# Record-table prefill with distinct row indices for empty records, and a new home for the zero operand of the scans and the second table's fill

A Trainium2 kernel in raw Bass, reviewed for correctness before it was run.

## The reference

~~~python
import numpy as np
import jax
import jax.numpy as jnp
def _softmax(x, axis=-1):
    return jax.nn.softmax(x, axis=axis)
def _gelu(x):
    return jax.nn.gelu(x, approximate=True)
def _silu(x):
    return jax.nn.silu(x)
def _sigmoid(x):
    return jax.nn.sigmoid(x)
def _layernorm(x, axis=-1, eps=1e-05):
    m = jnp.mean(x, axis=axis, keepdims=True)
    v = jnp.var(x, axis=axis, keepdims=True)
    return (x - m) / jnp.sqrt(v + eps)
def _scatter_add(tgt, idx, src, axis=0):
    return tgt.at[idx].add(src)
def _segment_sum(src, seg, n):
    return jax.ops.segment_sum(src, seg, n)
kernel_name = 'mk_gnn_preln_d4_gnn_r16_819a9d'
def setup_inputs(seed: int=0):
    np.random.seed(seed)
    _w = jnp.asarray
    def _rec_inputs():
        import jax
        import jax.numpy as jnp
        _gk = jax.random.key(seed)
        x = -0.0001006 + 1 * jax.random.normal(jax.random.fold_in(_gk, 1), (6250, 96), jnp.float32)
        src = jax.random.randint(jax.random.fold_in(_gk, 2), (100000,), 0, 6250, jnp.int32)
        dst = jnp.minimum((6250 * jax.random.uniform(jax.random.fold_in(_gk, 3), (100000,)) ** 2.0).astype(jnp.int32), 99999)
        _o = jnp.argsort(dst, stable=True)
        src = src[_o]
        dst = dst[_o]
        edge_attr_32 = 0.000196303 + 1.00016 * jax.random.normal(jax.random.fold_in(_gk, 12), (100000, 32), jnp.float32)
        edge_type_8 = jax.random.randint(jax.random.fold_in(_gk, 14), (100000,), 0, 8, jnp.int32)
        return (x, src, dst, edge_attr_32, edge_type_8)
    x, src, dst, edge_attr_32, edge_type_8 = _rec_inputs()
    def _L0_gnn_setup():
        import jax, jax.numpy as jnp
        import numpy as np
        N_NODES = 3125
        N_EDGES = 50000
        IN_DIM = 96
        OUT_DIM = 96
        EDGE_DIM = 32
        BN_EPS = 1e-05
        key = jax.random.key(seed)
        ks = jax.random.split(key, 12)
        x = jax.random.normal(ks[0], (N_NODES, IN_DIM), dtype=jnp.float32)
        edge_index = jax.random.randint(ks[1], (2, N_EDGES), 0, N_NODES, dtype=jnp.int64)
        edge_attr = jax.random.normal(ks[2], (N_EDGES, EDGE_DIM), dtype=jnp.float32)
        We = jax.random.normal(ks[3], (EDGE_DIM, IN_DIM), dtype=jnp.float32) / np.sqrt(EDGE_DIM)
        be = jnp.zeros((IN_DIM,), dtype=jnp.float32)
        W1 = jax.random.normal(ks[4], (IN_DIM, OUT_DIM), dtype=jnp.float32) / np.sqrt(IN_DIM)
        b1 = jnp.zeros((OUT_DIM,), dtype=jnp.float32)
        W2 = jax.random.normal(ks[5], (OUT_DIM, OUT_DIM), dtype=jnp.float32) / np.sqrt(OUT_DIM)
        b2 = jnp.zeros((OUT_DIM,), dtype=jnp.float32)
        gamma = jnp.ones((OUT_DIM,), dtype=jnp.float32)
        beta = jnp.zeros((OUT_DIM,), dtype=jnp.float32)
        return {'x': x, 'edge_index': edge_index, 'edge_attr': edge_attr, 'We': We, 'be': be, 'W1': W1, 'b1': b1, 'W2': W2, 'b2': b2, 'gamma': gamma, 'beta': beta}
    _L0_gnn_all = _L0_gnn_setup()
    _L0_gnn_in = {k: v for k, v in _L0_gnn_all.items() if k in ('We', 'be', 'W1', 'b1', 'W2', 'b2', 'gamma', 'beta')}
    del _L0_gnn_all
    def _L1_gnn_setup():
        import jax, jax.numpy as jnp
        import numpy as np
        N_NODES = 3125
        def gcn_conv(x, src, dst, W, b, n):
            ones = jnp.ones(src.shape[0], dtype=x.dtype)
            deg = jax.ops.segment_sum(ones, dst, num_segments=n) + jnp.asarray(1.0, x.dtype)
            dinv = jax.lax.rsqrt(deg)
            h = x @ W
            norm = dinv[src] * dinv[dst]
            msg = h[src] * norm[:, None]
            out = jax.ops.segment_sum(msg, dst, num_segments=n)
            out = out + h * (dinv * dinv)[:, None] + b
            return out
        key = jax.random.key(seed)
        ks = jax.random.split(key, 9)
        C, D_T = (96, 384)
        E = 50000
        x = jax.random.normal(ks[0], (N_NODES, C), dtype=jnp.float32)
        edge_index = jax.random.randint(ks[1], (2, E), 0, N_NODES, dtype=jnp.int64)
        t_emb = jax.random.normal(ks[2], (1, D_T), dtype=jnp.float32)
        s = 1.0 / np.sqrt(C)
        W1 = jax.random.uniform(ks[3], (C, C), jnp.float32, -s, s)
        b1 = jnp.zeros((C,), jnp.float32)
        W2 = jax.random.uniform(ks[4], (C, C), jnp.float32, -s, s)
        b2 = jnp.zeros((C,), jnp.float32)
        st = 1.0 / np.sqrt(D_T)
        We = jax.random.uniform(ks[5], (D_T, C), jnp.float32, -st, st)
        be = jax.random.uniform(ks[6], (C,), jnp.float32, -st, st)
        return {'x': x, 'edge_index': edge_index, 't_emb': t_emb, 'W1': W1, 'b1': b1, 'W2': W2, 'b2': b2, 'We': We, 'be': be}
    _L1_gnn_all = _L1_gnn_setup()
    _L1_gnn_in = {k: v for k, v in _L1_gnn_all.items() if k in ('t_emb', 'W1', 'b1', 'W2', 'b2', 'We', 'be')}
    del _L1_gnn_all
    def _L2_gnn_setup():
        import jax, jax.numpy as jnp
        import numpy as np
        N_NODES = 3125
        N_EDGES = 50000
        H_DIM = 96
        N_RELS = 8
        N_BASES = 8
        SUBMAT = H_DIM // N_BASES
        N_LAYERS = 2
        key = jax.random.key(seed)
        k1, k2, k3, k4, k5, k6 = jax.random.split(key, 6)
        h = jax.random.normal(k1, (N_NODES, H_DIM), dtype=jnp.float32)
        weights = jax.random.normal(k2, (N_LAYERS, N_RELS, N_BASES, SUBMAT, SUBMAT), dtype=jnp.float32) * 0.1
        loop_w = jax.random.normal(k3, (N_LAYERS, H_DIM, H_DIM), dtype=jnp.float32) * 0.1
        bias = jnp.zeros((N_LAYERS, H_DIM), dtype=jnp.float32)
        src = jax.random.randint(k4, (N_EDGES,), 0, N_NODES, dtype=jnp.int64)
        dst = jax.random.randint(k5, (N_EDGES,), 0, N_NODES, dtype=jnp.int64)
        etype = jax.random.randint(k6, (N_EDGES,), 0, N_RELS, dtype=jnp.int64)
        return {'h': h, 'weights': weights, 'loop_w': loop_w, 'bias': bias, 'src': src, 'dst': dst, 'etype': etype}
    _L2_gnn_all = _L2_gnn_setup()
    _L2_gnn_in = {k: v for k, v in _L2_gnn_all.items() if k in ('weights', 'loop_w', 'bias')}
    del _L2_gnn_all
    def _L3_gnn_setup():
        import jax, jax.numpy as jnp
        import numpy as np
        K = 10
        ALPHA = 0.1
        BETA = 0.9
        N_NODES = 3125
        N_EDGES = 50000
        D_FEAT = 96
        key = jax.random.key(seed)
        k1, k2, k3 = jax.random.split(key, 3)
        x = jax.random.normal(k1, (N_NODES, D_FEAT), dtype=jnp.float32)
        row = jax.random.randint(k2, (N_EDGES,), 0, N_NODES, dtype=jnp.int64)
        col = jax.random.randint(k3, (N_EDGES,), 0, N_NODES, dtype=jnp.int64)
        edge_index = jnp.stack([row, col], axis=0)
        return {'x': x, 'edge_index': edge_index}
    _L3_gnn_all = _L3_gnn_setup()
    _L3_gnn_in = {k: v for k, v in _L3_gnn_all.items() if k in ()}
    del _L3_gnn_all
    return {'x': x, 'src': src, 'dst': dst, 'edge_attr_32': edge_attr_32, 'edge_type_8': edge_type_8, 'L0_gnn_We': _L0_gnn_in['We'], 'L0_gnn_be': _L0_gnn_in['be'], 'L0_gnn_W1': _L0_gnn_in['W1'], 'L0_gnn_b1': _L0_gnn_in['b1'], 'L0_gnn_W2': _L0_gnn_in['W2'], 'L0_gnn_b2': _L0_gnn_in['b2'], 'L0_gnn_gamma': _L0_gnn_in['gamma'], 'L0_gnn_beta': _L0_gnn_in['beta'], 'L1_gnn_t_emb': _L1_gnn_in['t_emb'], 'L1_gnn_W1': _L1_gnn_in['W1'], 'L1_gnn_b1': _L1_gnn_in['b1'], 'L1_gnn_W2': _L1_gnn_in['W2'], 'L1_gnn_b2': _L1_gnn_in['b2'], 'L1_gnn_We': _L1_gnn_in['We'], 'L1_gnn_be': _L1_gnn_in['be'], 'L2_gnn_weights': _L2_gnn_in['weights'], 'L2_gnn_loop_w': _L2_gnn_in['loop_w'], 'L2_gnn_bias': _L2_gnn_in['bias']}
def reference(x, src, dst, edge_attr_32, edge_type_8, L0_gnn_We, L0_gnn_be, L0_gnn_W1, L0_gnn_b1, L0_gnn_W2, L0_gnn_b2, L0_gnn_gamma, L0_gnn_beta, L1_gnn_t_emb, L1_gnn_W1, L1_gnn_b1, L1_gnn_W2, L1_gnn_b2, L1_gnn_We, L1_gnn_be, L2_gnn_weights, L2_gnn_loop_w, L2_gnn_bias):
    import jax
    import jax.numpy as jnp
    def _L0_gnn_ref(x, edge_index, edge_attr, We, be, W1, b1, W2, b2, gamma, beta):
        import jax, jax.numpy as jnp
        import numpy as np
        N_NODES = 3125
        N_EDGES = 50000
        IN_DIM = 96
        OUT_DIM = 96
        EDGE_DIM = 32
        BN_EPS = 1e-05
        src = edge_index[0]
        dst = edge_index[1]
        msg = jax.nn.relu(x[src] + edge_attr @ We + be)
        aggr = jax.ops.segment_sum(msg, dst, num_segments=x.shape[0])
        h = x + aggr
        h = jax.nn.relu(h @ W1 + b1) @ W2 + b2
        mean = jnp.mean(h, axis=0)
        var = jnp.mean(jnp.square(h - mean), axis=0)
        h = (h - mean) * jax.lax.rsqrt(var + BN_EPS) * gamma + beta
        return jax.nn.relu(h)
    def _L1_gnn_ref(x, edge_index, t_emb, W1, b1, W2, b2, We, be):
        import jax, jax.numpy as jnp
        import numpy as np
        N_NODES = 3125
        def gcn_conv(x, src, dst, W, b, n):
            ones = jnp.ones(src.shape[0], dtype=x.dtype)
            deg = jax.ops.segment_sum(ones, dst, num_segments=n) + jnp.asarray(1.0, x.dtype)
            dinv = jax.lax.rsqrt(deg)
            h = x @ W
            norm = dinv[src] * dinv[dst]
            msg = h[src] * norm[:, None]
            out = jax.ops.segment_sum(msg, dst, num_segments=n)
            out = out + h * (dinv * dinv)[:, None] + b
            return out
        src, dst = (edge_index[0], edge_index[1])
        n = x.shape[0]
        h = gcn_conv(x, src, dst, W1, b1, n)
        h = h + jax.nn.silu(t_emb @ We + be)
        h = jax.nn.silu(gcn_conv(h, src, dst, W2, b2, n))
        return x + h
    def _L2_gnn_ref(h, weights, loop_w, bias, src, dst, etype):
        import jax, jax.numpy as jnp
        import numpy as np
        N_NODES = 3125
        N_EDGES = 50000
        H_DIM = 96
        N_RELS = 8
        N_BASES = 8
        SUBMAT = H_DIM // N_BASES
        N_LAYERS = 2
        N, D = h.shape
        L, R, B, S, _ = weights.shape
        E = src.shape[0]
        in_deg = jax.ops.segment_sum(jnp.ones((E,), dtype=h.dtype), dst, num_segments=N)
        node_norm = jnp.where(in_deg > 0, 1.0 / jnp.maximum(in_deg, 1.0), 0.0)
        edge_norm = node_norm[dst][:, None]
        for l in range(L):
            xb = h.reshape(N, B, S)
            transformed = jnp.einsum('nbi,rbio->rnbo', xb, weights[l]).reshape(R, N, D)
            msg = transformed[etype, src] * edge_norm
            agg = jax.ops.segment_sum(msg, dst, num_segments=N)
            h_new = agg + h @ loop_w[l] + bias[l]
            h = jax.nn.relu(h_new) if l < L - 1 else h_new
        return h
    def _L3_gnn_ref(x, edge_index):
        import jax, jax.numpy as jnp
        import numpy as np
        K = 10
        ALPHA = 0.1
        BETA = 0.9
        N_NODES = 3125
        N_EDGES = 50000
        D_FEAT = 96
        n = x.shape[0]
        row, col = (edge_index[0], edge_index[1])
        ones = jnp.ones((edge_index.shape[1],), dtype=x.dtype)
        deg_row = jnp.maximum(jax.ops.segment_sum(ones, row, num_segments=n), 1.0)
        deg_col = jnp.maximum(jax.ops.segment_sum(ones, col, num_segments=n), 1.0)
        w = jax.lax.rsqrt(deg_row[row] * deg_col[col])
        def spmm(feat):
            msg = feat[col] * w[:, None]
            return jax.ops.segment_sum(msg, row, num_segments=n)
        h = x
        out = h
        for _ in range(K):
            out = spmm(out) * BETA + h * ALPHA
        theta = BETA ** K + ALPHA * sum((BETA ** i for i in range(K)))
        return out / jnp.asarray(theta, dtype=x.dtype)
    edge_index = jnp.stack([src, dst])
    h = jnp.maximum(_layernorm(x, axis=-1), 0.0)
    x = x + _L0_gnn_ref(h, edge_index, edge_attr_32, L0_gnn_We, L0_gnn_be, L0_gnn_W1, L0_gnn_b1, L0_gnn_W2, L0_gnn_b2, L0_gnn_gamma, L0_gnn_beta)
    h = jnp.maximum(_layernorm(x, axis=-1), 0.0)
    x = x + _L1_gnn_ref(h, edge_index, L1_gnn_t_emb, L1_gnn_W1, L1_gnn_b1, L1_gnn_W2, L1_gnn_b2, L1_gnn_We, L1_gnn_be)
    h = jnp.maximum(_layernorm(x, axis=-1), 0.0)
    x = x + _L2_gnn_ref(h, L2_gnn_weights, L2_gnn_loop_w, L2_gnn_bias, src, dst, edge_type_8)
    h = jnp.maximum(_layernorm(x, axis=-1), 0.0)
    x = x + _L3_gnn_ref(h, edge_index)
    return x
_drawn_inputs = setup_inputs
def setup_inputs(seed=0):
    import zlib
    import numpy as np
    out = dict(_drawn_inputs(seed))
    spreads = {'L0_gnn_be': (0.0, 0.1),
     'L0_gnn_b1': (0.0, 2.0),
     'L0_gnn_b2': (0.0, 2.0),
     'L0_gnn_gamma': (1.0, 0.2),
     'L0_gnn_beta': (0.0, 0.1),
     'L1_gnn_b1': (0.0, 0.365),
     'L1_gnn_b2': (0.0, 0.1),
     'L2_gnn_bias': (0.0, 0.1)}
    factors = {'L1_gnn_be': 8.0}
    for name, (base, spread) in spreads.items():
        noise = np.random.default_rng([zlib.crc32(name.encode()), seed]).standard_normal(out[name].shape)
        drawn = base * np.exp(spread * noise) if base else spread * noise
        out[name] = jnp.asarray(drawn.astype(out[name].dtype))
    for name, factor in factors.items():
        out[name] = (out[name] * factor).astype(out[name].dtype)
    return out
~~~

## The kernel before

This version passed the check below.

Parts that the change does not touch are left out, as marked.

~~~python
import concourse.bass as bass
from concourse import mybir
from contextlib import ExitStack
F32, I32 = mybir.dt.float32, mybir.dt.int32
F16, BF16, F8 = mybir.dt.float16, mybir.dt.bfloat16, mybir.dt.float8e4
U8, U16 = mybir.dt.uint8, mybir.dt.uint16
ALU, ACT = mybir.AluOpType, mybir.ActivationFunctionType
X = mybir.AxisListType.X
P = 128
N, D, E = 6250, 96, 100000
NB = -(-N // P)
LAST = N - (NB - 1) * P
W = NB * D
ED = 32
RELS, BASES = 8, 8
SUB = D // BASES
T_DIM = 384
STEPS = 10
ALPHA, BETA = 0.1, 0.9
THETA = BETA ** STEPS + ALPHA * sum(BETA ** i for i in range(STEPS))
EC = E // P
ER = E - EC * P
ECP = EC + 1
CH = 71
NCH = EC // CH
assert NCH * CH == EC and NCH % 2 == 1
MC = 11
MCH = EC // MC
RING_S = 4
assert MCH * MC == EC and MCH % RING_S == RING_S - 1
GT = 8
SLOTS = 4
T = 832
assert T >= E // P + NB and T % (GT * SLOTS) == 0
ROUNDS = T // (GT * SLOTS)
PADT = GT
GROUPS = T // GT
RW = 4 + D
RS = D + 1
SW = 2
BANK = 512
CB = BANK // D
NQ = -(-NB // CB)
NT = -(-NB // 4)
PARTS = tuple((lo, min(NB, lo + 4 * CB)) for lo in range(0, NB, 4 * CB))
FIRST = PARTS[0][1]
CONSTS = 13
ZEROS = 80
WEIGHTS = 4 + 2 * (BASES + 2) + 4 + 4 + 4 + 2
SB = 7
SG = NB // SB
KC = 34
KN = ECP // KC
assert KN * KC == ECP and KN % 2 == 1
QC = 4 * MC
QN = EC // QC
QL = ECP - QN * QC
assert QN == 17 and QL == 3 * MC + 1 and QC * SG <= 512
assert SG * SB == NB and SG == 7
GC = SB * P
CELLS = NB * SG
PAIRS = 1152
PER_SLOT = 12
PAIR_RING = 12
HERE = 6
IN_FLIGHT = 3
LAG = 2
PHASES = ((4, 192), (8, 576), (12, T))
WORDS = 64
WORD_ROUNDS = 1 + -(-(T - PHASES[0][1]) // (WORDS * SLOTS))
TAKE = PAIRS // 3
HALF_SLOT = 6
assert E // P + NB + (SG - 1) * NB <= PAIRS and sum(r for r, _ in PHASES) + LAG == ROUNDS
assert (ROUNDS - LAG) * SLOTS * PER_SLOT == PAIRS and CELLS % 2 == 1
assert all(t >= min(T, PER_SLOT * SLOTS * sum(r for r, _ in PHASES[:i + 1])) for i, (_, t) in enumerate(PHASES))
TURNS = -(-NB // 4)
ROWS_A = ROUNDS
MOST = 16
ZS = 64.0
WIDE, TINY = 512.0, 1e-30
# ... lines 81 to 93 left out
def build(nc, x, src, dst, edge_attr_32, edge_type_8, L0_gnn_We, L0_gnn_be, L0_gnn_W1, L0_gnn_b1,
# ... lines 95 to 97 left out
    with ctx:
        ctx.enter_context(nc.allow_non_contiguous_dma("small weights, transposed on the way"))
        def sb(name, shape, dt=F32):
            return ctx.enter_context(nc.sbuf_tensor(name, shape, dt))
        def sem(name):
            return ctx.enter_context(nc.semaphore(name))
        rec_dst = nc.dram_tensor("rec_dst", (P * T, RW), I32).ap()
        rec_src = nc.dram_tensor("rec_src", (P * T, SW), I32).ap()
        table = nc.dram_tensor("node_table", (P * NB, D), F32).ap()
        table_rel = nc.dram_tensor("relation_table", (P * NB * RELS, D), F32).ap()
        table_rows = table.rearrange("(p b) f -> p (b f)", p=P)
        table_rel_rows = table_rel.rearrange("(p b r) f -> p b (r f)", p=P, b=NB)
        block_dram = nc.dram_tensor("target_blocks", (SG * P, P), BF16).ap()
        counts = nc.dram_tensor("edge_counts", (SG, P, NB * GC), U8).ap()
        counts_T = nc.dram_tensor("edge_counts_T", (SG, P, NB * GC), U8).ap()
        cell_dram = nc.dram_tensor("pairs_at_cell_end", (NB, SG), I32).ap()
        rec_dst_rows = rec_dst.rearrange("(p t) w -> p (t w)", p=P)
        rec_src_rows = rec_src.rearrange("(p t) w -> p (t w)", p=P)
        xs = sb("x_residual", [P, W])
        h = sb("h", [P, W])
# ... lines 118 to 121 left out
        hT = hT_whole[0:D, :]
        tile_rows = sb("table_rows_of_tiles", [P, 2 * T], I32)
        row_src, row_rel = tile_rows[:, 0:T], tile_rows[:, T:2 * T]
        src_col = sb("source_column", [P, T])
        by_src = tile_rows[:, :].rearrange("p (t w) -> p t w", w=SW)
        loc_dst = sb("place_of_target", [P, T])
        tiles_dst = sb("block_of_tile_dst", [1, T + 2 * PADT], I32)
        record_row = sb("record_row", [P, ECP], I32)
        srow, rrow, dloc = tile_rows[:, 0:ECP], tile_rows[:, ECP:2 * ECP], loc_dst[:, 0:ECP]
        drow = tile_rows[:, 0:ECP]
# ... lines 132 to 134 left out
        def work(k, dt=F32):
# ... lines 136 to 138 left out
            return v.bitcast(dt) if dt != F32 else v
        assert 6 * ECP <= W and 2 * ECP <= NB * P
        ints = {"src": work(0, I32), "dst": work(1, I32), "type": work(2, I32)}
        blk = {"src": work(3), "dst": work(4)}
        cum, eq, pos_f = work(5), work(6, I32), work(7)
        zero_row = acc[:, 0:ECP]
        blk_d, blk_s, grp = halves(tab, 4301, ECP), halves(tab, ECP, ECP), halves(tab, ECP + 391, ECP)
        of_group = halves(tab, 2 * ECP, ECP * SG).rearrange("p (c g) -> p c g", g=SG)
        assert 2 * ECP + ECP * SG // 2 <= 4301 and 4301 + ECP // 2 <= W and 391 * 2 == ECP
        rows = sb("rows", [P, SLOTS, GT, RS])
        flat = rows[:, :, :, :].rearrange("p s t w -> p (s t w)")
        low, high = flat[:, 0:ECP].bitcast(I32), flat[:, ECP:2 * ECP].bitcast(I32)
        low_t, high_t = hT_whole[:, 0:ECP].bitcast(I32), hT_whole[:, ECP:2 * ECP].bitcast(I32)
        cell_counts = hT_whole[0:NB, 0:SG * ECP].rearrange("p (g c) -> p g c", g=SG)
        ends_hi = halves(acc, 0, SG * ECP)[0:NB, :].rearrange("p (g c) -> p g c", g=SG)
        ends_lo = halves(flat, 0, SG * ECP)[0:NB, :].rearrange("p (g c) -> p g c", g=SG)
        block_T = halves(hT_whole, 0, QC * P)
        same = [halves(hT_whole, QC * P // 2 + i * BANK // 2, BANK) for i in range(3)]
        at_sel = QC * P // 2 + 3 * BANK // 2
        picked = hT_whole[:, at_sel:at_sel + QC * SG].rearrange("p (c g) -> p c g", g=SG)
        place_f = hT_whole[:, at_sel + QC * SG:at_sel + QC * (SG + 1)]
        place_i = hT_whole[:, at_sel + QC * (SG + 1):at_sel + QC * (SG + 2)].bitcast(I32)
        place_h = hT_whole[:, at_sel + QC * (SG + 2):at_sel + QC * (SG + 3)].bitcast(I32)
        assert SG * ECP <= NB * P and at_sel + QC * (SG + 3) <= NB * P
        onehot = sb("onehot", [P, 2, GT * P])
        degree_rows = onehot[0:TURNS, 0, 0:BANK]
        idx_st = sb("staged_rows", [P, SLOTS, GT], I32)
        rec_in = sb("records_in", [P, SLOTS, GT, RW], I32)
        rec_flat = rec_in[:, :, :, :].rearrange("p s t w -> p (s t w)").bitcast(F32)
        ea_in = rec_flat[:, 0:RING_S * MC * ED].rearrange("p (s w) -> p s w", s=RING_S)
        ZW = RW * T // ZEROS
        zeros = rec_flat[:, RING_S * MC * ED:RING_S * MC * ED + ZW]
        block_rows = halves(rec_flat, RING_S * MC * ED + ZW, SG * P)
        assert ZW * ZEROS == RW * T and ZW >= ECP and RING_S * MC * ED + ZW + SG * P // 2 <= SLOTS * GT * RW
        STAGE = 4736
        stage_flat = sb("staged_records", [P, STAGE])
        stage = stage_flat[:, 0:RING_S * MC * RW].bitcast(I32).rearrange("p (s c w) -> p s c w", s=RING_S, c=MC)
        stage_src = stage_flat[:, 0:2 * CH * SW].bitcast(I32).rearrange("p (s c w) -> p s c w", s=2, c=CH)
        stage_pos_flat = sb("staged_record_rows", [P, 2 * CH], I32)
        stage_pos = stage_pos_flat[:, 0:RING_S * MC].rearrange("p (s c) -> p s c", s=RING_S)
        stage_pos_src = stage_pos_flat[:, :].rearrange("p (s c) -> p s c", s=2)
        eaT = sb("edge_features_T", [P, 3 * P])
        REL = 6
        rel_st = [stage_flat[:, i * RELS * D:(i + 1) * RELS * D] for i in range(2)] \
            + [flat[:, i * RELS * D:(i + 1) * RELS * D] for i in range(REL - 2)]
        assert (REL - 2) * RELS * D <= SLOTS * GT * RS
        def bytes_of(a, lo, n, dt):
            size = 2 if dt == F16 else 1 if dt == F8 else 4
            return a[:, lo // 4:(lo + n * size) // 4].bitcast(dt) if dt != F32 else a[:, lo // 4:lo // 4 + n]
        stage_f = stage_flat
        one_pair = (GC + P) * 2
        TABLES = 1552
        assert GROUPS * (2 + PER_SLOT // 4) <= TABLES and TABLES * 4 + (PAIR_RING - HERE) * one_pair <= W * 4
        ring = [(stage_f, i * one_pair) for i in range(HERE)] \
            + [(tab, TABLES * 4 + i * one_pair) for i in range(PAIR_RING - HERE)]
        code_oh = [bytes_of(a, lo, GC, F16) for a, lo in ring]
        place_oh = [bytes_of(a, lo + GC * 2, P, F16) for a, lo in ring]
        cell_st = [bytes_of(stage_f, HERE * one_pair + i * GC, GC, F8) for i in range(SG)]
        assert HERE * one_pair + SG * GC <= STAGE * 4
        idx_all = hT_whole[:, 0:4 * T].bitcast(I32).rearrange("p (t w) -> p t w", w=4)
        at_ge = 4 * T
        cell_ge = halves(hT_whole, at_ge, SG * TAKE)[0:NB, :].rearrange("p (g k) -> p g k", g=SG)
        cell_over_b = halves(hT_whole, at_ge + SG * TAKE // 2, SG * P)[0:NB, :].rearrange("p (g n) -> p g n", g=SG)
        assert at_ge + SG * TAKE // 2 + SG * P // 2 <= NB * P
        group_base = tile_rows[:, 0:PAIRS].bitcast(F32)
        ROW = 2 + PER_SLOT // 4
        pe_words = tab[0:1, 0:GROUPS * ROW].bitcast(I32)
        pe_word = pe_words.rearrange("a (s w) -> a s w", w=ROW)
        tile_base = tab[0:1, TABLES:TABLES + T].bitcast(I32)
        pair_cell, pair_bank = (tab[0:1, TABLES + T + i * TAKE:TABLES + T + (i + 1) * TAKE].bitcast(I32) for i in range(2))
        assert TABLES + T + 2 * TAKE <= W and PAIRS <= 2 * T
        cell_ends = record_row[0:1, 0:CELLS]
        rel_bytes = 2 * RELS * D * 4
        turn_in = bytes_of(stage_f, rel_bytes, SG * GC, F8)
        turn_out = bytes_of(stage_f, rel_bytes + SG * GC, SG * GC, F8)
        assert rel_bytes + 2 * SG * GC <= STAGE * 4 and RING_S * MC * RW <= STAGE
        over = sb("over_16", [P, CELLS])
        slot_bytes = SB * GC
        slots = [bytes_of(hT_whole, i * slot_bytes, slot_bytes, F8) for i in range(4)] \
            + [bytes_of(stage_f, i * slot_bytes, slot_bytes, F8) for i in range(3)]
        assert 3 * slot_bytes <= STAGE * 4
        z = tab[:, :].bitcast(F16).rearrange("p (b f) -> p b f", f=2 * D)
        sums = flat[:, 0:SB * 2 * D].rearrange("p (b f) -> p b f", f=2 * D)
        total = flat[:, SB * 2 * D:SB * 3 * D]
        ident = sb("ident", [P, P])
        ones = sb("ones", [P, P])
        before = sb("before", [P, P])
        upto = sb("upto", [NB, NB])
# ... lines 227 to 235 left out
        part_no = sb("partition_number", [P, 1])
        cell_tot = sb("cell_total", [NB, SG])
        cell_end = sb("cell_end", [NB, SG])
        cell_zero = sb("cell_zero", [NB, SG])
        cell_first = sb("cell_first_tile", [NB, SG])
        cell_n = sb("cell_tiles", [NB, SG])
        cell_over = sb("cell_shares_tile", [NB, SG])
        cell_pairs = sb("cell_pairs", [NB, SG])
        cell_i = sb("cell_int", [NB, SG], I32)
        cell_lim = sb("cell_limit", [NB, SG])
        pair_w = sb("pair_weights", [NB, 2, P], BF16)
# ... lines 247 to 257 left out
        cols = sb("L0_columns", [D, 4])
        rw = [sb(f"relation_W{i}", [D, RELS * D]) for i in range(2)]
        lw = [sb(f"loop_W{i}", [D, D]) for i in range(2)]
        bias2 = sb("L2_bias", [P, 2, D])
# ... lines 262 to 271 left out
        tot = sb("tot", [P, NB])
        tot_i = sb("tot_i", [P, NB], I32)
        ends = sb("ends", [P, NB])
        start = sb("start", [P, NB])
        totT = sb("totT", [NB, 1])
        totT_i = sb("totT_i", [NB, 1], I32)
        endT = sb("endT", [NB, 1])
        deg = {"dst": sb("deg_dst", [P, NB]), "src": sb("deg_src", [P, NB])}
# ... lines 280 to 294 left out
        WORDS_T = 1 + PER_SLOT // 6
        dve_words = loc_dst[0:1, 0:GROUPS * WORDS_T].bitcast(I32)
        dve_word = dve_words.rearrange("a (s w) -> a s w", w=WORDS_T)
        slot_base = loc_dst[0:1, GROUPS * WORDS_T:GROUPS * (WORDS_T + 1)].bitcast(I32)
        assert GROUPS * (WORDS_T + 1) <= T <= 1024 and PER_SLOT <= 16 and NB <= 64
        minus_one = sb("minus_one", [P, 1])
        most = sb("most", [P, 1])
# ... lines 302 to 304 left out
        psum = ctx.enter_context(nc.psum_tensor("bank", [P, 8 * BANK], F32))
# ... lines 306 to 309 left out
        HALF = GC // 2
# ... lines 311 to 460 left out
        def _(sp):
# ... lines 462 to 470 left out
            def load_ea(slot, at, read):
                if read is not None:
                    sp.wait_ge(ea_read, read)
                sp.dma_start(ea_in[:, slot, :], ea_cols[:, bass.ds(at, MC * ED)]).then_inc(ea_arrived[slot], 16)
            for n in range(RING_S):
                load_ea(n, n * MC * ED, None)
            for j in range(4):
                sp.dma_start(we_diag[j * ED:(j + 1) * ED, j * D:(j + 1) * D], L0_gnn_We).then_inc(weights_in, 16)
            for l in range(2):
                for b in range(BASES):
                    to = rw[l][b * SUB:(b + 1) * SUB, :].rearrange("i (r c) -> i r c", r=RELS)[:, :, b * SUB:(b + 1) * SUB]
                    sp.dma_start(to, L2_gnn_weights[l, :, b, :, :].rearrange("r i o -> i r o")).then_inc(weights_in, 16)
                sp.dma_start(lw[l][:, :], L2_gnn_loop_w[l, :, :]).then_inc(weights_in, 16)
                sp.dma_start(bias2[:, l, :], L2_gnn_bias[l:l + 1, :].broadcast_to([P, D])).then_inc(weights_in, 16)
            for to, a in ((w1a, L0_gnn_W1), (w2a, L0_gnn_W2), (w1b, L1_gnn_W1), (w2b, L1_gnn_W2)):
                sp.dma_start(to[:, :], a).then_inc(weights_in, 16)
            for j, a in enumerate((L0_gnn_b1, L0_gnn_b2, L0_gnn_gamma, L0_gnn_beta)):
                sp.dma_start(cols[:, j:j + 1], a.rearrange("(p c) -> p c", c=1)).then_inc(weights_in, 16)
            for to, a in ((be_row, L0_gnn_be), (b1_row, L1_gnn_b1), (b2_row, L1_gnn_b2), (be1_row, L1_gnn_be)):
                sp.dma_start(to[:, :], a.rearrange("(a f) -> a f", a=1).broadcast_to([P, D])).then_inc(weights_in, 16)
            sp.dma_start(we1[:, :, :], L1_gnn_We.rearrange("(c p) f -> p c f", p=P)).then_inc(weights_in, 16)
            sp.dma_start(t_col[:, :], L1_gnn_t_emb.rearrange("a (c p) -> p (a c)", p=P)).then_inc(weights_in, 16)
            sp.wait_ge(zeros_made, 1)
            for k in range(ZEROS):
                sp.dma_start(rec_dst_rows[:, k * ZW:(k + 1) * ZW], zeros.bitcast(I32)).then_inc(rec_zero, 16)
            for k in range(2):
                sp.dma_start(rec_src_rows[:, k * T:(k + 1) * T], zeros[:, 0:T].bitcast(I32)).then_inc(rec_zero, 16)
            with sp.Fori(0, MCH // RING_S - 1) as i:
                for slot in range(RING_S):
                    n = RING_S * (i + 1) + slot
                    load_ea(slot, n * (MC * ED), RING_S * i + slot + 1)
            for slot in range(MCH % RING_S):
                n = MCH - MCH % RING_S + slot
                load_ea(slot, n * MC * ED, n - RING_S + 1)
            sp.wait_ge(ea_read, MCH - RING_S + 1)
            sp.dma_start(ea_in[0:ER, RING_S - 1, 0:ED], edge_attr_32[EC * P:E, :]).then_inc(ea_arrived[RING_S - 1], 16)
            sp.wait_ge(table_ready, 1)
            sp.dma_start(table_rows, tab[:, :]).then_inc(table_out, 16)
            for i in range(RING_S):
                sp.wait_ge(scattered[i], 16 * MC * ((MCH + RING_S - 1 - i) // RING_S))
            sp.wait_ge(last_scattered, 16)
            rec_tiles = rec_dst_rows.rearrange("p (t w) -> p t w", w=RW)
            def load_records(G, g):
                sp.wait_ge(rec_free, G + 1)
                sp.dma_start(rec_in[:, g, :, :].rearrange("p t w -> p (t w)"),
                             rec_dst_rows[:, bass.ds(G * (GT * RW), GT * RW)]).then_inc(rec_arrived[g], 16)
            def load_words(phase, lo, hi):
                sp.dma_start(idx_all[:, lo:hi, :], rec_tiles[:, lo:hi, 0:4]).then_inc(idx_all_in[phase], 16)
# ... lines 519 to 568 left out
            with sp.Else():
# ... lines 570 to 581 left out
                sp.wait_ge(last_scattered, 32)
                sp.dma_start(tile_rows[:, :], rec_src_rows).then_inc(by_src_in, 16)
                sp.wait_ge(by_src_in, 16)
                with sp.Fori(0, STEPS) as k:
# ... lines 586 to 591 left out
            sp.wait_ge(y_out, 32)
        @block.gpsimd
        def _(pool):
            made = 0
            def const(ins):
                nonlocal made
                made += 1
                ins.then_inc(consts, 1)
            const(nc.gpsimd.memset(ident[:, :], 0.0))
            const(nc.gpsimd.memset(ones[:, :], 1.0))
            const(nc.gpsimd.memset(after[:, :], 1.0))
            pool.wait_ge(consts, made)
            const(nc.gpsimd.affine_select(out=after[:, :], in_=after[:, :], compare_op=ALU.is_gt, fill=0.0,
                                          base=0, pattern=[[0, 4], [-1, P]], channel_multiplier=1))
            const(nc.gpsimd.iota(blk_no[:, :], pattern=[[1, NB]], base=0, channel_multiplier=0,
                                 allow_small_or_imprecise_dtypes=True))
            const(nc.gpsimd.iota(grp_no[:, :], pattern=[[1, SG]], base=0, channel_multiplier=0,
                                 allow_small_or_imprecise_dtypes=True))
            const(nc.gpsimd.iota(part_no[:, :], pattern=[[0, 1]], base=0, channel_multiplier=1,
                                 allow_small_or_imprecise_dtypes=True))
            const(nc.gpsimd.affine_select(out=ident[:, :], in_=ident[:, :], compare_op=ALU.not_equal, fill=1.0,
                                          base=0, pattern=[[-1, P]], channel_multiplier=1))
            const(nc.gpsimd.affine_select(out=before[:, :], in_=ones[:, :], compare_op=ALU.is_gt, fill=0.0,
                                          base=0, pattern=[[1, P]], channel_multiplier=-1))
            const(nc.gpsimd.affine_select(out=upto[:, :], in_=ones[0:NB, 0:NB], compare_op=ALU.is_ge, fill=0.0,
                                          base=0, pattern=[[1, NB]], channel_multiplier=-1))
            const(nc.gpsimd.iota(places[:, :], pattern=[[0, GT], [1, P]], base=1, channel_multiplier=0,
                                 allow_small_or_imprecise_dtypes=True))
            const(nc.gpsimd.iota(tile_no[:, :], pattern=[[1, T]], base=0, channel_multiplier=0,
                                 allow_small_or_imprecise_dtypes=True))
            const(nc.gpsimd.iota(col_no[:, :], pattern=[[1, GC]], base=0, channel_multiplier=0,
                                 allow_small_or_imprecise_dtypes=True))
            assert made == CONSTS
            def begin():
                pool.sem_inc(begun, 1)
            at = bass.IndirectOffsetOnAxis
            def scatter_dst(slot, number):
                pool.wait_ge(staged, number)
                begin()
                for c in range(MC):
                    pool.indirect_dma_start(out=rec_dst, out_offset=at(ap=stage_pos[:, slot, c:c + 1], axis=0),
                                            in_=stage[:, slot, c, :], in_offset=None).then_inc(scattered[slot], 16)
            pool.wait_ge(rec_zero, 16 * (ZEROS + 2))
            with pool.Fori(0, MCH // RING_S) as i:
                for slot in range(RING_S):
                    scatter_dst(slot, RING_S * i + slot + 1)
            for slot in range(MCH % RING_S):
                scatter_dst(slot, MCH - MCH % RING_S + slot + 1)
            pool.wait_ge(last_staged, 1)
            pool.indirect_dma_start(out=rec_dst, out_offset=at(ap=record_row[0:ER, EC:ECP], axis=0),
                                    in_=stage[0:ER, RING_S - 1, 0, :], in_offset=None).then_inc(last_scattered, 16)
            def gather(g, source, index, width=D):
                for j in range(GT):
                    pool.indirect_dma_start(out=rows[:, g, j, 0:D], out_offset=None, in_=source,
                                            in_offset=at(ap=index(g, j), axis=0)).then_inc(gathered[g], 16)
            pool.wait_ge(table_out, 16)
            with pool.Fori(0, ROUNDS) as it:
                for g in range(SLOTS):
                    pool.wait_ge(rec_arrived[g], 16 * (it + 1))
                    pool.wait_ge(rows_free, (it * SLOTS + g + 1) * GT)
                    begin()
                    gather(g, table, lambda g, j: rec_in[:, g, j, 0:1])
            def gather_all(source, first):
                with pool.Fori(0, ROUNDS) as it:
                    for g in range(SLOTS):
                        pool.wait_ge(idx_in[g], (first - ROUNDS + it + 1) * 16)
                        begin()
                        gather(g, source, lambda g, j: idx_st[:, g, j:j + 1])
            def gather_relations(l, first):
                for j in range(REL):
                    pool.wait_ge(rel_out[j], 16 * (((l + 1) * NB + REL - 1 - j) // REL))
                gather_all(table_rel, first)
            pool.wait_ge(flag_ready, 1)
            over_most = pool.value_load(flag[0:1, 0:1], min_val=0, max_val=1)
            with pool.If(over_most == 0):
                for l in range(2):
                    gather_relations(l, (1 + l) * ROUNDS)
            with pool.Else():
                for n in range(2):
                    pool.wait_ge(table_out, 16 * (2 + n))
                    gather_all(table, (1 + n) * ROUNDS)
                for l in range(2):
                    gather_relations(l, (3 + l) * ROUNDS)
                nc.gpsimd.iota(tile_no[:, :], pattern=[[1, T]], base=0, channel_multiplier=0,
                               allow_small_or_imprecise_dtypes=True).then_inc(consts, 1)
                def scatter_src(slot, number):
                    pool.wait_ge(s_staged, number)
                    begin()
                    for c in range(CH):
                        pool.indirect_dma_start(out=rec_src, out_offset=at(ap=stage_pos_src[:, slot, c:c + 1], axis=0),
                                                in_=stage_src[:, slot, c, :], in_offset=None).then_inc(s_scattered[slot], 16)
                with pool.Fori(0, (NCH - 1) // 2) as i:
                    for slot in range(2):
                        scatter_src(slot, 2 * i + slot + 1)
                scatter_src(0, NCH)
                pool.wait_ge(last_staged, 2)
                pool.indirect_dma_start(out=rec_src, out_offset=at(ap=record_row[0:ER, EC:ECP], axis=0),
                                        in_=stage_src[0:ER, 1, 0, :], in_offset=None).then_inc(last_scattered, 16)
                with pool.Fori(0, STEPS) as k:
                    pool.wait_ge(table_out, 16 * (k + 4))
                    begin()
                    gather_all(table, (k + 5) * ROUNDS)
        @block.scalar
        def _(act):
# ... lines 696 to 706 left out
            for i in range(KN):
                act.wait_ge(of_block_used, i + 1)
                nc.scalar.copy(cell_counts[:, :, i * KC:(i + 1) * KC],
                               count_bank[i % 2][0:NB, 0:KC * SG].rearrange("p (c g) -> p g c", g=SG)).then_inc(counted_sb, 1)
            for g in range(SG):
                act.wait_ge(ends_ready, g + 1)
                nc.scalar.activation(ends_hi[:, g, :], cell_counts[:, g, :], ACT.Identity, scale=-1.0).then_inc(ends_hi_ready, 1)
            def load_blocks(c0, n):
                act.dma_start(block_T[0:NB, 0:n * P], block_dram[c0:c0 + n, :].rearrange("(a c) p -> a (c p)", a=1)
# ... lines 716 to 722 left out
            def keep_edges(slot, n, scattered_before=None):
                act.wait_ge(ea_read, n + 1)
                nc.scalar.copy(eaT[:, 0:2 * P], edge_T[:, 0:2 * P])
                nc.scalar.copy(eaT[0:3 * ED, 2 * P:3 * P], edge_T[0:3 * ED, 2 * P:3 * P]).then_inc(ea_kept, 1)
                if scattered_before is not None:
                    act.wait_ge(scattered[slot], scattered_before)
# ... lines 729 to 774 left out
            act.wait_ge(ea_read, MCH + 1)
            nc.scalar.copy(eaT[0:ED, 0:ER], edge_T[0:ED, 0:ER]).then_inc(ea_kept, 1)
            act.wait_ge(scattered[RING_S - 1], 16 * MC * (MCH // RING_S))
            act.wait_ge(ea_out, MCH + 1)
# ... lines 779 to 941 left out
        def _(pe):
# ... lines 943 to 1051 left out
            pe.wait_ge(ea_arrived[RING_S - 1], (MCH // RING_S + 1) * 16)
            nc.tensor.transpose(edge_T[0:ED, 0:ER], ea_in[0:ER, RING_S - 1, 0:ED], ident[0:ER, 0:ER]).then_inc(ea_read, 1)
            pe.wait_ge(ea_kept, MCH + 1)
            pe.wait_ge(ea_used, MCH)
# ... lines 1056 to 1070 left out
            pe.wait_ge(pairs_known, 1)
            def field(word, low, wide, to):
                part = word & ((1 << (low + wide)) - (1 << low))
                part = part << (to - low) if low < to else part >> (low - to) if low > to else part
# ... lines 1075 to 1113 left out
            for rounds, _ in PHASES:
                with pe.Fori(0, rounds) as it:
                    for g in range(SLOTS):
                        G = (it + (LAG + at_round)) * SLOTS + g
# ... lines 1118 to 1309 left out
                        count(slot, 2 * i + slot, MC)
                count(0, MCH - 1, MC)
                count(1, MCH, 1)
                with pe.Fori(0, STEPS) as k:
                    sum_edges((k + 5) * ROUNDS)
        @block.vector
        def _(dve):
            chain = Count(dve_step)
            def then(ins):
                chain.step(ins)
                dve.wait_ge(chain.sem, chain.value)
            V = nc.vector
            V.memset(ints["dst"][:, EC:ECP], 2 * NB * P)
            V.memset(ints["src"][:, EC:ECP], 2 * NB * P)
            V.memset(ints["type"][:, EC:ECP], 0).then_inc(edges_set, 1)
            V.memset(zeros, 0.0).then_inc(zeros_made, 1)
            V.memset(xs[:, (NB - 1) * D:W], 0.0)
            V.memset(we_diag[:, :], 0.0)
            V.memset(minus[:, :], -float(MOST))
            V.memset(minus_one[:, :], -1.0)
            V.memset(cell_zero[:, :], 0.0)
            V.memset(pair_w[:, 0, :], 1.0)
            V.memset(pair_w[:, 1, :], -float(SG - 1))
            V.memset(count_in_row[:, 0:TURNS - 1], 0.0)
            V.memset(count_in_row[:, TURNS:2 * TURNS - 1], 0.0)
            V.memset(count_in_row[:, TURNS - 1:TURNS], 1.0)
            V.memset(rw[0][:, :], 0.0)
            V.memset(rw[1][:, :], 0.0)
            V.memset(stage_flat[:, 0:2 * RELS * D], 0.0).then_inc(memset_done, 1)
            def node_stats(lo=0, hi=NB):
                for b in range(lo, hi):
# ... lines 1341 to 1385 left out
            then(V.scalar_tensor_tensor(srow[:, :], low_t, float(NB), high_t, ALU.mult, ALU.add))
            then(V.scalar_tensor_tensor(rrow[:, :], srow[:, :], float(RELS), ints["type"], ALU.mult, ALU.add))
            then(V.tensor_scalar(high_t, high_t, 37.0, None, ALU.mult))
            then(V.tensor_scalar(high_t, high_t, 8, None, ALU.logical_shift_right))
            then(V.tensor_copy(grp, high_t))
            then(V.tensor_tensor(of_group, grp_no[:, :].unsqueeze(1).broadcast_to([P, ECP, SG]),
                                 grp.unsqueeze(2).broadcast_to([P, ECP, SG]), ALU.is_equal))
            for i in range(KN):
                if i >= 2:
                    dve.wait_ge(of_block_used, i - 1)
                V.tensor_tensor(of_block[:, i % 2, :, :], blk_no[:, :].unsqueeze(1).broadcast_to([P, KC, NB]),
                                blk_d[:, i * KC:(i + 1) * KC].unsqueeze(2).broadcast_to([P, KC, NB]),
                                ALU.is_equal).then_inc(of_block_ready, 1)
            dve.wait_ge(counted_sb, KN)
            then(V.tensor_reduce(cell_tot[:, :], cell_counts, X, ALU.add))
            then(V.tensor_reduce(totT[:, :], cell_tot[:, :], X, ALU.add))
            then(V.tensor_scalar(totT_i[:, :], totT[:, :], float(P - 1), None, ALU.add))
            then(V.tensor_scalar(totT_i[:, :], totT_i[:, :], 7, None, ALU.logical_shift_right))
            then(V.tensor_scalar(totT[:, :], totT_i[:, :], 1.0, None, ALU.max))
            dve.sem_inc(tilesT_ready, 1)
            then(V.tensor_tensor_scan(cell_end[:, :], cell_tot[:, :], zeros[0:NB, 0:SG], 0.0, ALU.add, ALU.add))
            then(V.tensor_tensor(cell_end[:, :], cell_end[:, :], cell_tot[:, :], ALU.subtract))
            dve.wait_ge(endT_ready, 1)
            then(V.tensor_copy(endT[:, :], tbank[1][0:NB, 0:1]))
            then(V.tensor_tensor(totT[:, :], endT[:, :], totT[:, :], ALU.subtract))
            then(V.tensor_scalar(totT[:, :], totT[:, :], float(P), None, ALU.mult))
            then(V.tensor_scalar(cell_end[:, :], cell_end[:, :], totT[:, 0:1], None, ALU.add))
            for g in range(SG):
                V.tensor_tensor_scan(cell_counts[:, g, :], cell_counts[:, g, :], zeros[0:NB, 0:ECP],
                                     cell_end[:, g:g + 1], ALU.add, ALU.add).then_inc(ends_ready, 1)
            for g in range(SG):
                dve.wait_ge(ends_hi_ready, g + 1)
                V.scalar_tensor_tensor(ends_lo[:, g, :], cell_counts[:, g, :], -1.0, ends_hi[:, g, :], ALU.mult,
                                       ALU.subtract).then_inc(ends_lo_ready, 1)
            dve.wait_ge(ends_lo_ready, SG)
            def block_columns(number, columns):
                dve.wait_ge(block_row_in, 16 * (number + 1))
                V.tensor_scalar(block_T[0:NB, 0:columns * P], block_T[0:NB, 0:columns * P], part_no[0:NB, 0:1], None,
                                ALU.is_equal).then_inc(block_T_ready, 1)
            def record_rows(number, columns, c0):
                n = columns
                dve.wait_ge(places_ps, number + 1)
                then(V.tensor_tensor(picked[:, 0:n, :], place_bank[:, 0:n * SG].rearrange("p (c g) -> p c g", g=SG),
                                     of_group[:, c0:c0 + n, :], ALU.mult))
# ... lines 1430 to 1495 left out
            dve.wait_ge(last_staged, 1)
            then(V.tensor_copy(cell_i[:, :], cell_end[:, :]))
            then(V.tensor_scalar(cell_i[:, :], cell_i[:, :], 7, None, ALU.logical_shift_right))
            then(V.tensor_copy(cell_first[:, :], cell_i[:, :]))
            then(V.tensor_scalar(cell_lim[:, 0:1], endT[:, :], -1.0, None, ALU.add))
            then(V.tensor_scalar(cell_first[:, :], cell_first[:, :], cell_lim[:, 0:1], None, ALU.min))
            then(V.tensor_tensor(cell_n[:, :], cell_end[:, :], cell_tot[:, :], ALU.add))
            then(V.tensor_scalar(cell_n[:, :], cell_n[:, :], -1.0, 0.0, ALU.add, ALU.max))
            then(V.tensor_copy(cell_i[:, :], cell_n[:, :]))
# ... lines 1505 to 1579 left out
            def add_messages(it, g, paired=False):
# ... lines 1581 to 1584 left out
                m = rows[:, g, :, 0:D]
                V.tensor_tensor(m, m, rec_in[:, g, :, 4:RW].bitcast(F32), ALU.add).then_inc(pre_ready, 1)
                dve.wait_ge(pre_ready, it * SLOTS + g + 1)
                V.tensor_scalar(m, m, 0.0, None, ALU.max).then_inc(msg_ready, 1)
# ... lines 1589 to 1623 left out
            for g in range(SLOTS):
                G = (LAG - 1) * SLOTS + g
# ... lines 1626 to 1630 left out
            for n, (rounds, hi) in enumerate(PHASES):
# ... lines 1632 to 1636 left out
                with dve.Fori(0, rounds) as it:
                    for g in range(SLOTS):
                        G = (it + (LAG + at_round)) * SLOTS + g
# ... lines 1640 to 1648 left out
            def sum_edges(first, places_of):
                def slot_onehot(it, g):
                    make_onehot(g, (it + first) * SLOTS + g, places_of(it * (SLOTS * GT) + g * GT))
                def add_slot(it, g):
                    A = (it + (first - ROUNDS)) * SLOTS + g
# ... lines 1654 to 1936 left out
_INS = ["x", "src", "dst", "edge_attr_32", "edge_type_8", "L0_gnn_We", "L0_gnn_be", "L0_gnn_W1", "L0_gnn_b1",
        "L0_gnn_W2", "L0_gnn_b2", "L0_gnn_gamma", "L0_gnn_beta", "L1_gnn_t_emb", "L1_gnn_W1", "L1_gnn_b1",
        "L1_gnn_W2", "L1_gnn_b2", "L1_gnn_We", "L1_gnn_be", "L2_gnn_weights", "L2_gnn_loop_w", "L2_gnn_bias"]
def kernel(**inputs):
# ... lines 1941 to 1946 left out
    for name in _INS:
        a = _np.ascontiguousarray(inputs[name])
        arrays[f"in_{name}"] = a
        args.append(nc.dram_tensor(f"in_{name}", a.shape, _mybir.dt.from_np(a.dtype), kind="ExternalInput").ap())
    args.append(nc.dram_tensor("out_x", (N, D), _mybir.dt.float32, kind="ExternalOutput").ap())
# ... lines 1952 to 1955 left out
~~~

## The change

Empty slots of the record table used to hold index 0, so every padding gather read the same table row. The fill pattern now gives each padding record of a zeroed block of 13 tiles its own valid node row (word 0) and relation row (word 1), made by two GpSimd iotas, and the block is copied out with 64 DMAs. That block is no longer all zeros. The zero operand of the scans and the zero fill of `rec_src` therefore come from the part of `stage_flat` that the Vector engine already clears at the start.

~~~diff
--- before.py
+++ after.py
@@ -44,9 +44,11 @@
 NT = -(-NB // 4)
 PARTS = tuple((lo, min(NB, lo + 4 * CB)) for lo in range(0, NB, 4 * CB))
 FIRST = PARTS[0][1]
 CONSTS = 13
-ZEROS = 80
+FILLS = 64
+FILL_TILES = T // FILLS
+assert FILL_TILES * FILLS == T and FILL_TILES <= NB
 WEIGHTS = 4 + 2 * (BASES + 2) + 4 + 4 + 4 + 2
 SB = 7
 SG = NB // SB
 KC = 34
@@ -165,12 +167,13 @@
         idx_st = sb("staged_rows", [P, SLOTS, GT], I32)
         rec_in = sb("records_in", [P, SLOTS, GT, RW], I32)
         rec_flat = rec_in[:, :, :, :].rearrange("p s t w -> p (s t w)").bitcast(F32)
         ea_in = rec_flat[:, 0:RING_S * MC * ED].rearrange("p (s w) -> p s w", s=RING_S)
-        ZW = RW * T // ZEROS
-        zeros = rec_flat[:, RING_S * MC * ED:RING_S * MC * ED + ZW]
+        ZW = RW * FILL_TILES
+        empty = rec_flat[:, RING_S * MC * ED:RING_S * MC * ED + ZW]
+        empty_records = empty.bitcast(I32).rearrange("p (t w) -> p t w", w=RW)
         block_rows = halves(rec_flat, RING_S * MC * ED + ZW, SG * P)
-        assert ZW * ZEROS == RW * T and ZW >= ECP and RING_S * MC * ED + ZW + SG * P // 2 <= SLOTS * GT * RW
+        assert ZW * FILLS == RW * T and RING_S * MC * ED + ZW + SG * P // 2 <= SLOTS * GT * RW
         STAGE = 4736
         stage_flat = sb("staged_records", [P, STAGE])
         stage = stage_flat[:, 0:RING_S * MC * RW].bitcast(I32).rearrange("p (s c w) -> p s c w", s=RING_S, c=MC)
         stage_src = stage_flat[:, 0:2 * CH * SW].bitcast(I32).rearrange("p (s c w) -> p s c w", s=2, c=CH)
@@ -207,8 +210,10 @@
         tile_base = tab[0:1, TABLES:TABLES + T].bitcast(I32)
         pair_cell, pair_bank = (tab[0:1, TABLES + T + i * TAKE:TABLES + T + (i + 1) * TAKE].bitcast(I32) for i in range(2))
         assert TABLES + T + 2 * TAKE <= W and PAIRS <= 2 * T
         cell_ends = record_row[0:1, 0:CELLS]
+        no_counts = stage_flat[:, 0:2 * RELS * D]
+        assert T <= 2 * RELS * D and ECP <= 2 * RELS * D
         rel_bytes = 2 * RELS * D * 4
         turn_in = bytes_of(stage_f, rel_bytes, SG * GC, F8)
         turn_out = bytes_of(stage_f, rel_bytes + SG * GC, SG * GC, F8)
         assert rel_bytes + 2 * SG * GC <= STAGE * 4 and RING_S * MC * RW <= STAGE
@@ -489,13 +494,13 @@
             for to, a in ((be_row, L0_gnn_be), (b1_row, L1_gnn_b1), (b2_row, L1_gnn_b2), (be1_row, L1_gnn_be)):
                 sp.dma_start(to[:, :], a.rearrange("(a f) -> a f", a=1).broadcast_to([P, D])).then_inc(weights_in, 16)
             sp.dma_start(we1[:, :, :], L1_gnn_We.rearrange("(c p) f -> p c f", p=P)).then_inc(weights_in, 16)
             sp.dma_start(t_col[:, :], L1_gnn_t_emb.rearrange("a (c p) -> p (a c)", p=P)).then_inc(weights_in, 16)
-            sp.wait_ge(zeros_made, 1)
-            for k in range(ZEROS):
-                sp.dma_start(rec_dst_rows[:, k * ZW:(k + 1) * ZW], zeros.bitcast(I32)).then_inc(rec_zero, 16)
+            sp.wait_ge(zeros_made, 3)
+            for k in range(FILLS):
+                sp.dma_start(rec_dst_rows[:, k * ZW:(k + 1) * ZW], empty.bitcast(I32)).then_inc(rec_zero, 16)
             for k in range(2):
-                sp.dma_start(rec_src_rows[:, k * T:(k + 1) * T], zeros[:, 0:T].bitcast(I32)).then_inc(rec_zero, 16)
+                sp.dma_start(rec_src_rows[:, k * T:(k + 1) * T], no_counts[:, 0:T].bitcast(I32)).then_inc(rec_zero, 16)
             with sp.Fori(0, MCH // RING_S - 1) as i:
                 for slot in range(RING_S):
                     n = RING_S * (i + 1) + slot
                     load_ea(slot, n * (MC * ED), RING_S * i + slot + 1)
@@ -621,8 +626,12 @@
                                  allow_small_or_imprecise_dtypes=True))
             const(nc.gpsimd.iota(col_no[:, :], pattern=[[1, GC]], base=0, channel_multiplier=0,
                                  allow_small_or_imprecise_dtypes=True))
             assert made == CONSTS
+            pool.wait_ge(zeros_made, 1)
+            for word, rows_each in ((0, 1), (1, RELS)):
+                nc.gpsimd.iota(empty_records[:, :, word], pattern=[[rows_each, FILL_TILES]], base=0,
+                               channel_multiplier=rows_each * NB).then_inc(zeros_made, 1)
             def begin():
                 pool.sem_inc(begun, 1)
             at = bass.IndirectOffsetOnAxis
             def scatter_dst(slot, number):
@@ -630,9 +639,9 @@
                 begin()
                 for c in range(MC):
                     pool.indirect_dma_start(out=rec_dst, out_offset=at(ap=stage_pos[:, slot, c:c + 1], axis=0),
                                             in_=stage[:, slot, c, :], in_offset=None).then_inc(scattered[slot], 16)
-            pool.wait_ge(rec_zero, 16 * (ZEROS + 2))
+            pool.wait_ge(rec_zero, 16 * (FILLS + 2))
             with pool.Fori(0, MCH // RING_S) as i:
                 for slot in range(RING_S):
                     scatter_dst(slot, RING_S * i + slot + 1)
             for slot in range(MCH % RING_S):
@@ -1321,9 +1330,9 @@
             V = nc.vector
             V.memset(ints["dst"][:, EC:ECP], 2 * NB * P)
             V.memset(ints["src"][:, EC:ECP], 2 * NB * P)
             V.memset(ints["type"][:, EC:ECP], 0).then_inc(edges_set, 1)
-            V.memset(zeros, 0.0).then_inc(zeros_made, 1)
+            V.memset(empty, 0.0).then_inc(zeros_made, 1)
             V.memset(xs[:, (NB - 1) * D:W], 0.0)
             V.memset(we_diag[:, :], 0.0)
             V.memset(minus[:, :], -float(MOST))
             V.memset(minus_one[:, :], -1.0)
@@ -1402,17 +1411,17 @@
             then(V.tensor_scalar(totT_i[:, :], totT[:, :], float(P - 1), None, ALU.add))
             then(V.tensor_scalar(totT_i[:, :], totT_i[:, :], 7, None, ALU.logical_shift_right))
             then(V.tensor_scalar(totT[:, :], totT_i[:, :], 1.0, None, ALU.max))
             dve.sem_inc(tilesT_ready, 1)
-            then(V.tensor_tensor_scan(cell_end[:, :], cell_tot[:, :], zeros[0:NB, 0:SG], 0.0, ALU.add, ALU.add))
+            then(V.tensor_tensor_scan(cell_end[:, :], cell_tot[:, :], no_counts[0:NB, 0:SG], 0.0, ALU.add, ALU.add))
             then(V.tensor_tensor(cell_end[:, :], cell_end[:, :], cell_tot[:, :], ALU.subtract))
             dve.wait_ge(endT_ready, 1)
             then(V.tensor_copy(endT[:, :], tbank[1][0:NB, 0:1]))
             then(V.tensor_tensor(totT[:, :], endT[:, :], totT[:, :], ALU.subtract))
             then(V.tensor_scalar(totT[:, :], totT[:, :], float(P), None, ALU.mult))
             then(V.tensor_scalar(cell_end[:, :], cell_end[:, :], totT[:, 0:1], None, ALU.add))
             for g in range(SG):
-                V.tensor_tensor_scan(cell_counts[:, g, :], cell_counts[:, g, :], zeros[0:NB, 0:ECP],
+                V.tensor_tensor_scan(cell_counts[:, g, :], cell_counts[:, g, :], no_counts[0:NB, 0:ECP],
                                      cell_end[:, g:g + 1], ALU.add, ALU.add).then_inc(ends_ready, 1)
             for g in range(SG):
                 dve.wait_ge(ends_hi_ready, g + 1)
                 V.scalar_tensor_tensor(ends_lo[:, g, :], cell_counts[:, g, :], -1.0, ends_hi[:, g, :], ALU.mult,
~~~

## The check

The check is the build for the chip, then a run in the instruction-level simulator with its race detector on. The run must end, and the outputs must be finite and agree with the reference within bounds. The ways it can end:

A. it passes
B. a data race: two accesses to the same memory (SBUF, PSUM or DRAM) that nothing orders, a PSUM bank conflict among them
C. a semaphore race: a wait that different increments can meet, or an increment or clear that is not ordered with a wait and can change what the wait sees
D. deadlock or hang: instructions wait on each other for ever, whether the build finds the cycle, the simulator stops, or the run times out
E. NaN or inf turns up in an output or on the way
F. wrong values: finite, but they differ from the reference by more than the check allows
G. a read of memory that was never written or still holds another tile's data, or an access out of bounds
H. the build refuses the kernel: no space, an operand or instruction that the hardware rules do not allow, or a check of the builder such as low-precision accumulation
I. the chip stops the program with an error

## The review, before the run

**Sizes.** `FILL_TILES` = 832/64 = 13 and `ZW` = 100·13 = 1300. `empty` covers 1408..2708 of `rec_flat`. `block_rows` follows at 2708..3156, inside 3200, so nothing overlaps. 64·1300 = 83200 = `RW * T`, so the whole row is filled. Safe.

**Index values.** Word 0 is at most 127·49+12 = 6235, below 6272. Word 1 is at most 127·392+96 = 49880, below 50176. Both match `srow` = low·NB+high and `rrow` = srow·RELS+type. Only blocks 0..12 are named, which are real nodes, so the gathered rows are finite. The other words stay 0 and `places` starts at `base=1`, so padding still selects no target. The order of the words is visible only for word 0 (`rec_in[:, g, j, 0:1]`). Word 1 as the relation row is an inference, but a consistent one.

**`zeros_made`.** The Vector memset adds 1, Pool waits for 1, and the two iotas add 2. SP waits for 3, which needs all of them. Pool's own increments come after its wait, so they cannot meet it. The memset has no wait before it, so there is no cycle. The iotas write disjoint words and are separate from the `consts` count, which stays 13.

**`rec_zero`.** 64+2 DMAs add 16 each, and Pool waits for `16 * (FILLS + 2)`. Counts agree.

**`empty` overwritten later.** `load_records` reuses `rec_in`, but SP first waits on `scattered`. Pool scatters only after `rec_zero`. Ordered.

**Memset of `no_counts` before its DMA read.** The memset signals `memset_done`. SP must already wait on that before writing `we_diag` and `rw`, which are cleared without increments of their own. The wait itself lies in lines not shown, but the earlier version needed it. Probably safe.

**Scans reading `no_counts`.** They run on the Vector engine after the memset, with many chained waits between. The Scalar engine waits `ends_ready, g + 1` for all seven groups before it reaches `keep_edges`. Its stage writes therefore follow the scans. Safe.

**SP's fill reading `no_counts`.** This is the place that deserves the least trust. `sp.dma_start(rec_src_rows[...], no_counts[:, 0:T]...)` reads `stage_flat[:, 0:832]`. `stage` is `stage_flat[:, 0:4400]`, and ring slot 0 covers columns 0..1100. So the first staged chunk overwrites what this DMA reads.

The DMA's only completion signal is `rec_zero`. Pool waits on it before the first scatter, but Pool does not write `stage`. Any other wait for the full count would have named `ZEROS`, which the patch removes, and only Pool's line needed the edit.

The ring's own guard does not help on the first trip. `scattered_before` defaults to `None`, since a fresh slot has nothing to wait for. `begun` and `scattered` come from Pool only after `staged`, which means after the write.

`ea_arrived` does not help either. The first four edge loads are issued before the fills. Later loads are for later chunks, and the first staged chunk does not wait for them.

The old `zeros` lay in `rec_flat`, where the chain `rec_zero` → scatter → `scattered` → `load_records` protected the read. Moving the source to `stage_flat` leaves that chain.

The timing is not comfortable. The two DMAs come behind 64 fills of 128·1300·4 = 665,600 bytes, about 42.6 MB. At roughly 360 GB/s that is about 118 µs. The histogram and scans that precede staging are of a similar order. Even if they do not overlap, nothing orders them.

A bad fill would reach only `rec_src`, which the `Else` path uses, so a value check might miss it. The race detector should not.

**Numerics and build.** The zero operand and the scan shapes are unchanged, with 781+1 = 782 ≤ 1536 columns. The iotas write int32 with a step of 100 words on SBUF, which is legal.

Chances: A 9%, B 80%, C 2%, D 2%, E 1%, F 2%, G 2%, H 2%, I 0%.

Forecast: B

## The result

The version failed with a data race.

~~~text
RaceCondition: Single-core race (core 0)
WRITE(staged_records) without proper synchronization with prior op READ(staged_records) that updates rec_zero to 1056, but this WRITE only waited on rec_zero >= 0. The prior op is SDMA packets on HWDGE queue of SP (qSPDynamicHW) engines 0,1,2,3,4,5,6,7,8,9,10,11,12,13,14,15 (#115 on engine 0).
Prior Instruction I-170 :  SP DMACopy out=[dt.int32@rec_src_set+832:[[1664, 128], [1, 832]]] in=[dt.int32@staged_records_set:[[4736, 128], [1, 832]]] queue=qSPDynamicHW mode=Copy oob_is_err=True cce_op=AluOpType.bypass single_packet=False ant_dge_precooked=True  update:S[rec_zero]+=16
Current Instruction I-3625 : ACT TensorCopy wait:S[ea_out]>=1 out=[dt.float32@staged_records_set+4:[[4736, 128], [100, 4], [1, 96]]] in=[dt.float32@bank_set+2048:[[4096, 128], [1, 384]]] 
~~~

## The repair

A later version passed the same check. Against the failing version:

~~~diff
--- before.py
+++ after.py
@@ -493,19 +493,20 @@
                 sp.dma_start(cols[:, j:j + 1], a.rearrange("(p c) -> p c", c=1)).then_inc(weights_in, 16)
             for to, a in ((be_row, L0_gnn_be), (b1_row, L1_gnn_b1), (b2_row, L1_gnn_b2), (be1_row, L1_gnn_be)):
                 sp.dma_start(to[:, :], a.rearrange("(a f) -> a f", a=1).broadcast_to([P, D])).then_inc(weights_in, 16)
             sp.dma_start(we1[:, :, :], L1_gnn_We.rearrange("(c p) f -> p c f", p=P)).then_inc(weights_in, 16)
             sp.dma_start(t_col[:, :], L1_gnn_t_emb.rearrange("a (c p) -> p (a c)", p=P)).then_inc(weights_in, 16)
             sp.wait_ge(zeros_made, 3)
             for k in range(FILLS):
                 sp.dma_start(rec_dst_rows[:, k * ZW:(k + 1) * ZW], empty.bitcast(I32)).then_inc(rec_zero, 16)
             for k in range(2):
-                sp.dma_start(rec_src_rows[:, k * T:(k + 1) * T], no_counts[:, 0:T].bitcast(I32)).then_inc(rec_zero, 16)
+                sp.dma_start(rec_src_rows[:, k * T:(k + 1) * T].rearrange("p (t w) -> p t w", t=FILL_TILES),
+                             empty_records[:, :, 4:4 + T // FILL_TILES]).then_inc(rec_zero, 16)
             with sp.Fori(0, MCH // RING_S - 1) as i:
                 for slot in range(RING_S):
                     n = RING_S * (i + 1) + slot
                     load_ea(slot, n * (MC * ED), RING_S * i + slot + 1)
             for slot in range(MCH % RING_S):
                 n = MCH - MCH % RING_S + slot
                 load_ea(slot, n * MC * ED, n - RING_S + 1)
             sp.wait_ge(ea_read, MCH - RING_S + 1)
             sp.dma_start(ea_in[0:ER, RING_S - 1, 0:ED], edge_attr_32[EC * P:E, :]).then_inc(ea_arrived[RING_S - 1], 16)
~~~

## Why

**The fault.** The change took the source of the `rec_src` fill out of `rec_in` and put it in the staging buffer:

`sp.dma_start(rec_src_rows[:, k * T:(k + 1) * T], no_counts[:, 0:T].bitcast(I32)).then_inc(rec_zero, 16)`

`no_counts` is `stage_flat[:, 0:2 * RELS * D]`, so each of the two DMAs reads columns 0..831 of `staged_records`. `stage` is a view of the same tensor. Its ring slot 0 is `MC * RW` = 11·100 = 1100 columns, 0..1099, and covers the whole source.

**The message, read back.**
- The prior read writes `rec_src_set+832`, which is the DMA with k = 1. It is the 66th increment of `rec_zero`: 64 fills and 2 more give 66·16 = 1056.
- The current write is a copy on the Scalar engine from PSUM to `staged_records_set+4`, four records of 96 words at a pitch of 100. Those are columns 4..99, 104..199, 204..299 and 304..399, the features of the first four records of slot 0. All lie inside 0..831.
- It waits for `ea_out` >= 1, so this is the first staged chunk.

**Why nothing orders them.** The DMA's own completion signal is `rec_zero`, and the first staged chunk waits for no load issued after the DMA. Pool waits for it with `pool.wait_ge(rec_zero, 16 * (FILLS + 2))` before its first scatter. The Scalar engine could learn of that through `scattered[slot]`, but `keep_edges` waits for it only `if scattered_before is not None`. The first use of a slot has no earlier scatter to wait for. The tool says the same: the write "only waited on rec_zero >= 0". From slot 0's second use on, a wait for `scattered` would carry the order, so the hole is the first trip of the ring.

The DMA with k = 0 reads the same columns and has the same hole. The message names only the other.

**Why the version before passed.** Its `zeros` lay in `rec_flat`. That memory is next written by `load_records`, and SP reaches that only after waiting for the full counts of `scattered` and `last_scattered`. Those come from Pool after its wait for `rec_zero`.

**The repair.** The source becomes `empty_records[:, :, 4:4 + T // FILL_TILES]`. 832/13 = 64, so it takes words 4..67 of each of the 13 records, 832 words in all. The rearranged destination has the same 13 by 64 shape. The iotas write only words 0 and 1, so these words still hold the memset's zeros. The block lies in `rec_in`, clear of `ea_in` below column 1408 and of `block_rows` from 2708, so the old chain orders the read before `load_records`.

This is a cure and not a silencing. No semaphore or check was altered, and the DMA no longer touches the staging buffer. The repaired version passed.

**What has nothing to do with it.** The iotas, the `zeros_made` count of 3 and the 64 fills are kept unchanged. The scans still read `no_counts` on the Vector engine. They come before staging through `ends_ready`, and they passed in the repaired version.

**Not settled.** The output does not show whether the write would really have overtaken the read, nor what the run would have computed. A wait for the full count of `rec_zero` on the Scalar engine before its first staging write should also order that engine's writes after the read (not run). Any other engine that writes slot 0 in the lines left out would need the same order.

## On a chip

It could do harm: the Trainium skill's "Trainium Architecture — The Big Picture" says engines synchronise only through semaphores, and none stands here between the DMA's read and the Scalar engine's write. If the two DMAs were still reading when slot 0 was first staged, feature bits could land in `rec_src` as integers, and the shown code reads that table only in the `Else` branch. Whether the timing allows it on a chip is not shown by any run.

## The review in hindsight

The forecast was right, and the pair it named is the pair in the message: SP's fill of `rec_src` from `no_counts` against the first staged chunk in slot 0. Three steps decided it. It worked out that slot 0 covers the first 1100 columns and so overlaps the source. It followed `rec_zero` to its one waiter, Pool, which does not write `stage`. And it saw that `scattered_before` is `None` on a slot's first use.

It also compared with the old place of `zeros` and named the chain that had protected it, which is the chain the repair goes back to. It used the diff well: another wait for the full count would have had to name `ZEROS`, and only Pool's line was edited.

A flaw in the timing estimate is real but changed nothing. "The histogram and scans that precede staging are of a similar order" carries no figure, while the fill time beside it is worked out at about 118 µs. The race did not need that comparison.

## What to carry to other kernels

When a constant block moves into another buffer, list every asynchronous reader of it and ask which wait the next writer of the new place makes on that reader's completion. The order that protected the old place does not move with it. In a ring, look at the first use of each slot by itself: it usually skips the wait for reuse, so for anything that read the memory before the ring began, look for another edge that reaches the slot's first writers. A semaphore that only a third engine waits for orders the writer only if the writer itself waits, directly or through others, for a signal which that engine gives after its wait.
